# A change to a kernel

A Trainium2 kernel in raw Bass. Each change is traced through the code before it is run; then its result is given, and at the end why.

## The inputs

From the reference program:

~~~python
kernel_name = 'mk_adj_resnorm_d1_adj_r2_5933f7'
_drawn_inputs = setup_inputs
def setup_inputs(seed: int=0):
    np.random.seed(seed)
    _w = jnp.asarray
    def _rec_inputs():
        import jax
        import jax.numpy as jnp
        _gk = jax.random.key(seed)
        x = -0.0001538 + 1 * jax.random.normal(jax.random.fold_in(_gk, 1), (8, 1024, 384), jnp.float32)
        _a = jax.random.bernoulli(jax.random.fold_in(_gk, 2), 0.0078125, (8, 1024, 1024))
        _a = jnp.logical_or(_a, jnp.eye(1024, dtype=bool))
        adj = _a
        return (x, adj)
    x, adj = _rec_inputs()
    def _L0_gnn_setup():
        import jax, jax.numpy as jnp
        import numpy as np
        B, S, H = (4, 1024, 384)
        NUM_HEADS = 6
        HEAD_SIZE = H // NUM_HEADS
        NEG = -9000000000000000.0
        def _heads(x):
            b, s, _ = x.shape
            return x.reshape(b, s, NUM_HEADS, HEAD_SIZE).transpose(0, 2, 1, 3)
        key = jax.random.key(seed)
        ks = jax.random.split(key, 10)
        seq_inputs = jax.random.normal(ks[0], (B, S, H), dtype=jnp.float32)
        gm = jax.random.randint(ks[1], (B, S, S), 0, 2) > 0
        graph_mask = gm | jnp.eye(S, dtype=bool)[None]
        sc = 1.0 / np.sqrt(H)
        Wq = jax.random.normal(ks[2], (H, H), dtype=jnp.float32) * sc
        bq = jnp.zeros((H,), dtype=jnp.float32)
        Wk = jax.random.normal(ks[3], (H, H), dtype=jnp.float32) * sc
        bk = jnp.zeros((H,), dtype=jnp.float32)
        Wv = jax.random.normal(ks[4], (H, H), dtype=jnp.float32) * sc
        bv = jnp.zeros((H,), dtype=jnp.float32)
        Wf = jax.random.normal(ks[5], (H, H), dtype=jnp.float32) * sc
        bf = jnp.zeros((H,), dtype=jnp.float32)
        return {'seq_inputs': seq_inputs, 'Wq': Wq, 'bq': bq, 'Wk': Wk, 'bk': bk, 'Wv': Wv, 'bv': bv, 'Wf': Wf, 'bf': bf, 'graph_mask': graph_mask}
    _L0_gnn_all = _L0_gnn_setup()
    _L0_gnn_in = {k: v for k, v in _L0_gnn_all.items() if k in ('Wq', 'bq', 'Wk', 'bk', 'Wv', 'bv', 'Wf', 'bf')}
    del _L0_gnn_all
    return {'x': x, 'adj': adj, 'L0_gnn_Wq': _L0_gnn_in['Wq'], 'L0_gnn_bq': _L0_gnn_in['bq'], 'L0_gnn_Wk': _L0_gnn_in['Wk'], 'L0_gnn_bk': _L0_gnn_in['bk'], 'L0_gnn_Wv': _L0_gnn_in['Wv'], 'L0_gnn_bv': _L0_gnn_in['bv'], 'L0_gnn_Wf': _L0_gnn_in['Wf'], 'L0_gnn_bf': _L0_gnn_in['bf']}
def setup_inputs(seed=0):
    import zlib
    import numpy as np
    out = dict(_drawn_inputs(seed))
    spreads = {'L0_gnn_bq': (0.0, 0.1),
     'L0_gnn_bk': (0.0, 0.1),
     'L0_gnn_bv': (0.0, 0.1),
     'L0_gnn_bf': (0.0, 0.1)}
    factors = {}
    for name, (base, spread) in spreads.items():
        noise = np.random.default_rng([zlib.crc32(name.encode()), seed]).standard_normal(out[name].shape)
        drawn = base * np.exp(spread * noise) if base else spread * noise
        out[name] = jnp.asarray(drawn.astype(out[name].dtype))
    for name, factor in factors.items():
        out[name] = (out[name] * factor).astype(out[name].dtype)
    return out
~~~

## The kernel

This version passes the check below. Parts that the changes do not touch are left out, as marked.

~~~python
from contextlib import ExitStack
import concourse.bass as bass
from concourse import mybir
F32 = mybir.dt.float32
F32R = mybir.dt.float32r
BF16 = mybir.dt.bfloat16
I32 = mybir.dt.int32
U16 = mybir.dt.uint16
U8 = mybir.dt.uint8
ALU = mybir.AluOpType
ACT = mybir.ActivationFunctionType
P = 128
HALF = 512
BIG = 2.0 ** 53
EPS = 1e-5
HUGE = 3.0e38
HEADS = 6
ROOT_MAGIC = 0x5F3759DF
NEWTON_STEPS = 3
ROOT_OPS = 4 * NEWTON_STEPS + 2
STEPS = 48
AHEAD = 11
PARTS = ("before", "first", "loop", "last", "after")
JOBS = ([(25, 1, ("x", 0)), (25, 1, ("x", 1)), (26, 1, ("x", 2)), (26, 1, ("x", 3)),
         (28, 1, ("x", 4)), (28, 1, ("x", 5)), (29, 1, ("x", 6)), (29, 1, ("x", 7)),
         (31, 1, ("k", 0, 0)), (32, 1, ("k", 0, 1)), (35, 1, ("k", 1, 0)), (37, 1, ("k", 1, 1)),
         (12, 0, ("k", 2, 0)), (15, 0, ("k", 2, 1)),
         (33, 1, ("q", 0)), (41, 1, ("q", 1)), (1, 0, ("q", 2)), (9, 0, ("q", 3)), (17, 0, ("q", 4)), (24, 0, ("q", 5)),
         (44, 1, ("v", 0)), (45, 1, ("v", 1)), (47, 1, ("v", 2)), (0, 0, ("v", 3)), (2, 0, ("v", 4)),
         (3, 0, ("v", 5)), (4, 0, ("v", 6)), (5, 0, ("v", 7))]
        + [(s, -1, ("p", n)) for n, s in enumerate((7, 8, 10, 11, 16, 19, 20, 21))]
        + [(46, 1, ("n", 0))] + [(8 * blk - 2, 0, ("n", blk)) for blk in range(1, 6)])
EXTRAS = ([(s, -1, ("load res", g)) for g, s in enumerate((1, 1, 12, 15))]
          + [(s, -1, ("residual", g)) for g, s in enumerate((4, 5, 14, 17))]
          + [(s, -1, ("root", g)) for g, s in enumerate((9, 12, 20, 22))]
          + [(s, -1, ("normalise", g)) for g, s in enumerate((10, 13, 21, 23))]
          + [(s, -1, ("store", g)) for g, s in enumerate((10, 13, 21, 23))]
          + [(s, 1, ("load x", g)) for g, s in enumerate((12, 12, 25, 26))]
          + [(s, 1, ("load adj", c)) for c, s in enumerate((27, 32, 35, 41))]
          + [(s, 1, ("mask", n)) for n, s in enumerate((30, 31, 33, 34, 39, 40, 43, 44))]
          + [(39, 1, ("turn adj", 0)), (47, 1, ("turn adj", 1))])
def in_batch(step):
    return step // STEPS, step % STEPS
def slot(s):
    def at(kind, step):
        db, t = in_batch(step)
        return (kind, db, t)
    def block_at(kind, first, *more):
        db, t = in_batch(s - first)
        return [(kind, db, (t // 8,) + more)] if t % 8 == 0 else []
    events = [at("seed", s + 1), ("scores", 0, s), ("exp", 0, s), at("max", s + AHEAD)]
    events += block_at("split", -3)
    events += block_at("sums", 10)
    events += [at("mix", s - 2)]
    events += block_at("raw", 9)
    events += [(job[0], db, job) for where, db, job in JOBS if where == s]
    for chunk in range(4):
        events += block_at("inverse", 11 + chunk, chunk)
    events += block_at("context", 14)
    events += block_at("context parts", 15)
    events += [at("add", s - 1)] if (s - 1) % 8 else []
    events += [(job[0], db, job) for where, db, job in EXTRAS if where == s]
    return events
def part(name):
    kept = {"before": (1,), "first": (0, 1), "loop": (-1, 0, 1), "last": (-1, 0), "after": (-1,)}[name]
    events = [e for s in range(STEPS) for e in slot(s) if e[1] in kept]
    if name == "before":
        for w, ahead_of in ((1, "k"), (0, "q"), (2, "v")):
            at = [e[0] for e in events].index(ahead_of)
            events.insert(at, ("weight", 1, w))
        events.append(("weight", 1, 3))
    return events
MISC = ("x", "k", "q", "v", "p", "n", "sums")
COUNTS = {"misc": MISC, "split job": ("x", "k", "q"), "seed": ("seed",), "scores": ("scores",), "exp": ("exp",),
# ... lines 75 to 79 left out
    def __init__(self, batches):
        self.batches = batches
        self.seen = {}
        parts = [("before", -1), ("first", 0)] + [("loop", b) for b in range(1, batches - 1)]
        for name, b in parts + [("last", batches - 1), ("after", batches)]:
            for kind, db, what in part(name):
                names = [n for n, kinds in COUNTS.items() if kind in kinds]
                if kind in ("load x", "load res", "store", "turn adj"):
                    names.append((kind, what[1] % 2))
                for n in names:
                    numbers = self.seen.setdefault(n, {})
                    numbers[(b + db, kind, what)] = len(numbers) + 1
    def through(self, at, counted, kind, db, what, preset=0):
        reg, b = at
        numbers = self.seen[counted]
        if reg is None:
            return numbers.get((b + db, kind, what), 0) + preset
        counts = [numbers.get((c + b + db, kind, what), 0) + preset for c in range(self.batches - 2)]
        stride = counts[1] - counts[0]
        assert counts == [counts[0] + c * stride for c in range(self.batches - 2)] and counts[0] > 0
        return reg * stride + counts[0]
def graph_attention(nc, x, adj, wq, bq, wk, bk, wv, bv, wf, bf, out):
    BATCH, S, H = x.shape
    FT = H // P
    TT = S // P
    HS = H // HEADS
    assert (S, H, HS, FT) == (1024, 384, 64, 3)
    SCALE = -1.0 / 8.0
# ... lines 108 to 111 left out
    with ExitStack() as ctx:
        def sb(name, shape, dt):
            return ctx.enter_context(nc.sbuf_tensor(name, shape, dt))
        def ps(name, shape):
            return ctx.enter_context(nc.psum_tensor(name, shape, F32))
        def sem(name):
            return ctx.enter_context(nc.semaphore(name))
        weight_hi = sb("weight_hi", [P, 4, FT, H], F32R)
        weight_lo = sb("weight_lo", [P, 4, FT, H], F32R)
        xt_hi = sb("xt_hi", [P, FT, S], F32R)
        xt_lo = sb("xt_lo", [P, FT, S], F32R)
        k_hi = sb("k_hi", [P, 3, S], F32R)
        k_lo = sb("k_lo", [P, 3, S], F32R)
        q_hi = sb("q_hi", [P, 3, HALF], F32R)
        q_lo = sb("q_lo", [P, 3, HALF], F32R)
        v_all = sb("v_all", [P, TT, H], F32)
        max_cols = sb("max_cols", [P, 4, P], F32R)
        max_rows = sb("max_rows", [P, 2, HALF], F32R)
        prob = sb("prob", [P, 4, 2, HALF], F32)
        prob_sum = sb("prob_sum", [P, 2, HALF], F32)
        x_in = sb("x_in", [P, 2, 2, H], F32)
        res = sb("res", [P, 2, 2, H], F32)
        adj_in = sb("adj_in", [P, 2, S], U8)
        mask = sb("mask", [P, TT, S], BF16)
        adj_t = sb("adj_t", [P, 4, S], U16)
        raw = sb("raw", [P, HALF], F32)
        inv_rows = sb("inv_rows", [P, HALF], F32)
        context = sb("context", [P, 2, 3, S], F32R)
        ident = sb("ident", [P, P], F32)
        ident_r = sb("ident_r", [P, P], F32R)
        minus_ones = sb("minus_ones", [P, P], F32R)
        ones = sb("ones", [P, HS], F32)
# ... lines 144 to 147 left out
        bv_rows = sb("bv_rows", [P, H], F32)
# ... lines 149 to 154 left out
        shift = sb("shift", [P, 2, 2], F32)
        score_ps = ps("score_ps", [P, 2, 2, HALF])
        max_ps = ps("max_ps", [P, 2, HALF])
        context_ps = ps("context_ps", [P, HALF])
        misc_ps = ps("misc_ps", [P, HALF])
        context_hi, context_lo = context[:, 0], context[:, 1]
        prob_flat = prob[:].rearrange("p a b c -> p (a b c)")
        res_flat = res[:].rearrange("p a b c -> p (a b c)")
        weight_raw = [flat[:, n * FT * H:(n + 1) * FT * H].rearrange("p (t h) -> p t h", t=FT)
                      for flat, n in ((prob_flat, 0), (prob_flat, 1), (prob_flat, 2), (res_flat, 0))]
        adj_t_bytes = adj_t[:].bitcast(U8).rearrange("p c (q e) -> p c q e", e=2)
        weights_in = [sem(f"weights_in{w}") for w in range(4)]
        qk_biases_in = sem("qk_biases_in")
# ... lines 168 to 170 left out
        weights_done = sem("weights_done")
        bits_set = sem("bits_set")
# ... lines 173 to 194 left out
        job_done = sem("job_done")
        hi_done = sem("hi_done")
        job_out = sem("job_out")
# ... lines 198 to 207 left out
        def through(at, counted, kind, db, what, preset=0):
            return order.through(at, counted, kind, db, what, preset)
        def step_through(at, kind, db, step):
            more, t = in_batch(step)
            return order.through(at, kind, kind, db + more, t)
        def block_through(at, kind, db, blk, *more):
            back, blk = blk // 6, blk % 6
            return order.through(at, kind, kind, db + back, (blk,) + more)
        def misc_before(at, kind, db, what):
            return through(at, "misc", kind, db, what) + (-1)
        def added_through(at, db, step):
            return step_through(at, "add", db, step + 1 if step % 8 == 0 else step)
        def run(engine, body):
            body("before", (None, -1))
            body("first", (None, 0))
            with engine.Fori(0, BATCH - 2) as c:
                body("loop", (c, 1))
            body("last", (None, BATCH - 1))
            body("after", (None, BATCH))
        def batch_index(at, db):
            reg, b = at
            return b + db if reg is None else reg + (b + db)
        block = ctx.enter_context(nc.Block())
        @block.sync
        def _(sp):
            def load_weight(w, src):
                sp.dma_start(weight_raw[w], src.rearrange("(t p) n -> p t n", p=P)).then_inc(weights_in[w], 16)
            def load_rest():
                load_weight(0, wq)
                for n, bias in enumerate((bq, bk)):
                    sp.dma_start(bias_raw[:, n, :], bias.rearrange("(t p) -> p t", p=P),
                                 allow_slow_non_contiguous=True).then_inc(qk_biases_in, 16)
                load_weight(2, wv)
                load_weight(3, wf)
                sp.dma_start(bv_rows[:], bv.partition_broadcast(P)).then_inc(vf_biases_in, 16)
                sp.dma_start(bf_rows[:], bf.partition_broadcast(P)).then_inc(vf_biases_in, 16)
            def body(name, at):
                if name == "first":
                    sp.wait_ge(weights_done, 4)
                for kind, db, what in part(name):
                    if kind == "load x":
                        g = what[1]
                        b = batch_index(at, db)
                        if g >= 2:
                            sp.wait_ge(job_done, through(at, "misc", "x", db, ("x", 2 * g - 3)))
                        else:
                            sp.wait_ge(job_done, through(at, "misc", "x", db - 1, ("x", 2 * g + 5)))
                        sp.sem_inc(sp_waited, 1)
                        sp.dma_start(x_in[:, g % 2], x_pairs[b, :, g]).then_inc(x_loaded[g % 2], 16)
                        if name == "before" and g == 1:
                            load_rest()
                    elif kind == "load res":
                        g = what[1]
                        b = batch_index(at, db)
                        before = (db, ("store", g - 2)) if g >= 2 else (db - 1, ("store", g + 2))
                        sp.wait_ge(stored[g % 2], through(at, ("store", g % 2), "store", *before, preset=1) * 16)
                        sp.sem_inc(sp_waited, 1)
                        sp.dma_start(res[:, g % 2], x_pairs[b, :, g]).then_inc(res_loaded[g % 2], 16)
                    elif kind == "store":
                        g = what[1]
                        b = batch_index(at, db)
                        sp.wait_ge(normalised, through(at, "normalise", kind="normalise", db=db,
                                                       what=("normalise", g)) * 2)
                        sp.sem_inc(sp_waited, 1)
                        sp.dma_start(out_pairs[b, :, g], res[:, g % 2]).then_inc(stored[g % 2], 16)
                    elif kind == "load adj":
                        c = what[1]
                        b = batch_index(at, db)
                        before = (db, ("mask", 2 * c - 1)) if c else (db - 1, ("mask", 7))
                        sp.wait_ge(mask_done, through(at, "mask", "mask", *before))
                        sp.sem_inc(sp_waited, 1)
                        sp.dma_start(adj_in[:], adj_pairs[b, :, c]).then_inc(adj_loaded, 16)
                    elif kind == "turn adj":
                        half = what[1]
                        b = batch_index(at, db)
                        sp.wait_ge(seeded, step_through(at, "seed", db - 1, 39 + 8 * half))
                        sp.sem_inc(sp_waited, 1)
                        for n in range(4 * half, 4 * half + 4):
                            rows = adj_pairs[b, :, n // 2, n % 2].bitcast(U16)
                            sp.dma_start_transpose(adj_t[:, :, n * P:(n + 1) * P], rows).then_inc(adj_turned[half], 16)
# ... lines 288 to 294 left out
        def _(pe):
            def three_products(dst, pieces):
                for t, (left_hi, left_lo, right_hi, right_lo) in enumerate(pieces):
                    pe.matmul(dst, left_hi, right_hi, start=(t == 0), stop=False)
                    pe.matmul(dst, left_hi, right_lo, start=False, stop=False)
                    last = pe.matmul(dst, left_lo, right_hi, start=False, stop=(t == FT - 1))
                return last
            def scores(at, db, t):
                blk, kt = t // 8, t % 8
                pair = blk // 2
                keys = slice(kt * P, (kt + 1) * P)
                pe.wait_ge(seeded, step_through(at, "seed", db, t))
                if kt == 0:
                    more, n = (db, blk)
                    pe.wait_ge(job_out, through(at, "misc", "n", more, ("n", n)))
                rows = [slice(0, 64), slice(64, P)]
                for k_part, q_part in ((k_hi, q_hi), (k_hi, q_lo), (k_lo, q_hi)):
                    for head in range(2):
                        pe.matmul(score_ps[:, t % 2, head], k_part[rows[head], pair, keys],
                                  q_part[rows[head], blk % 3, :], start=False, stop=False, skip_group_check=True)
                for head in range(2):
                    last = pe.matmul(score_ps[:, t % 2, head], minus_ones[rows[head], :],
                                     max_rows[rows[head], blk % 2, :], start=False, stop=True, skip_group_check=True)
                last.then_inc(scores_done, 1)
            def max_scores(at, db, m):
                blk, qt, half = m // 8, m % 8 // 2, m % 2
                pair = blk // 2
                pe.wait_ge(max_done, step_through(at, "max", db, m - 1))
                if m % 8 == 0:
                    pe.wait_ge(job_out, through(at, "misc", "q", db, ("q", blk)))
                for head in range(2):
                    rows = slice(64 * head, 64 * head + 64)
                    last = pe.matmul(max_ps[:, head], q_hi[rows, blk % 3, qt * P:(qt + 1) * P],
                                     k_hi[rows, pair, half * HALF:(half + 1) * HALF], start=True, stop=True)
                last.then_inc(max_scores_done, 1)
            def mix(at, db, u):
                blk, kt = u // 8, u % 8
                pe.wait_ge(exp_done, step_through(at, "exp", db, u))
                if kt == 0:
                    pe.wait_ge(raw_done, block_through(at, "raw", db, blk - 1))
                if blk == 0:
                    pe.wait_ge(job_out, through(at, "misc", "v", db, ("v", kt)))
                for head in range(2):
                    col = (2 * (blk // 2) + head) * HS
                    last = pe.matmul(context_ps[64 * head:64 * head + 64, :], v_all[:, kt, col:col + HS],
                                     prob[:, u % 4, head], start=(kt == 0), stop=(kt == 7))
                last.then_inc(mixed, 1)
            def body(name, at):
                for kind, db, what in part(name):
                    if kind == "weight" and what == 1:
                        pe.wait_ge(weights_done, 1)
                        ramp = weight_hi[:, 1].rearrange("p t h -> p (t h)")[:, 0:HALF]
                        for step in range(2):
                            for head in range(2):
                                pe.matmul(score_ps[:, step, head], weight_hi[:, 1, 0, 0:P], ramp, start=True,
                                          stop=True).then_inc(bits_set, 1)
                    elif kind == "weight":
                        pe.wait_ge(weights_done, through(at, "weight", "weight", db, what))
                    elif kind == "scores":
                        scores(at, db, what)
                    elif kind == "max":
                        max_scores(at, db, what)
                    elif kind == "mix":
                        mix(at, db, what)
                    elif kind in MISC:
                        pe.wait_ge(job_out, misc_before(at, kind, db, what))
                    if kind == "sums":
                        blk = what[0]
                        pe.wait_ge(added, step_through(at, "add", db, 8 * blk + 7))
                        for head in range(2):
                            last = pe.matmul(misc_ps[64 * head:64 * head + 64, :], ones[:], prob_sum[:, head],
                                             start=True, stop=True)
                        last.then_inc(job_done, 1)
                    elif kind == "n":
                        blk = what[1]
                        pe.wait_ge(low_split, block_through(at, "split", db, blk))
                        for qt in range(4):
                            last = pe.matmul(misc_ps[:, qt * P:(qt + 1) * P], max_cols[:, qt, :], ident_r[:],
                                             start=True, stop=True)
                        last.then_inc(job_done, 1)
                    elif kind == "x":
                        n = what[1]
                        pe.wait_ge(x_loaded[n // 2 % 2],
                                   through(at, ("load x", n // 2 % 2), "load x", db, ("load x", n // 2)) * 16)
                        for t in range(FT):
                            last = pe.transpose(misc_ps[:, t * P:(t + 1) * P],
                                                x_in[:, n // 2 % 2, n % 2, t * P:(t + 1) * P], ident[:])
                        last.then_inc(job_done, 1)
                    elif kind in ("k", "q"):
                        w, pair, piece = (1, what[1], what[2]) if kind == "k" else (0, what[1] // 2, what[1] % 2)
                        feat = slice(pair * P, (pair + 1) * P)
                        tok = slice(piece * HALF, (piece + 1) * HALF)
                        three_products(misc_ps[:], [
                            (weight_hi[:, w, t, feat], weight_lo[:, w, t, feat], xt_hi[:, t, tok], xt_lo[:, t, tok])
                            for t in range(FT)]).then_inc(job_done, 1)
                    elif kind == "v":
                        tok = slice(what[1] * P, (what[1] + 1) * P)
                        three_products(misc_ps[:, 0:H], [
                            (xt_hi[:, t, tok], xt_lo[:, t, tok], weight_hi[:, 2, t, :], weight_lo[:, 2, t, :])
                            for t in range(FT)]).then_inc(job_done, 1)
                    elif kind == "p":
                        n = what[1]
                        if n % 4 == 0:
                            pe.wait_ge(context_lo_done, block_through(at, "context parts", db, 4 + n // 4))
                        tok = slice(n * P, (n + 1) * P)
                        three_products(misc_ps[:, 0:H], [
                            (context_hi[:, t, tok], context_lo[:, t, tok], weight_hi[:, 3, t, :],
                             weight_lo[:, 3, t, :]) for t in range(FT)]).then_inc(job_done, 1)
            pe.wait_ge(consts_done, 3)
            run(pe, body)
        @block.scalar
        def _(act):
            def body(name, at):
                if name == "first":
                    act.wait_ge(weights_done, 4)
                for kind, db, what in part(name):
                    if kind == "weight":
                        act.wait_ge(weights_in[what], 16)
                        nc.scalar.activation(weight_hi[:, what], weight_raw[what], ACT.Copy,
                                             scale=SCALE if what == 0 else 1.0).then_inc(weights_hi_done, 1)
                        if what == 1:
                            act.wait_ge(bias_scaled, 2)
                    elif kind == "seed":
# ... lines 418 to 420 left out
                        if name == "before" and t == 0:
                            act.wait_ge(bits_set, 4)
                        if t % 8 == 0 and blk < 2:
                            act.wait_ge(adj_turned[half], through(at, ("turn adj", half), "turn adj", db,
                                                                  ("turn adj", half)) * 64)
                        act.wait_ge(exp_done, step_through(at, "exp", db, t - 2))
                        rows = adj_t_bytes[:, kt // 2, half * HALF:(half + 1) * HALF, kt % 2]
                        nc.scalar.activation(score_ps[:, t % 2], rows.unsqueeze(1).to_broadcast([P, 2, HALF]),
                                             ACT.Identity, scale=-BIG, bias=big[:]).then_inc(seeded, 1)
                    elif kind == "exp":
                        t = what
                        act.wait_ge(scores_done, step_through(at, "scores", db, t))
                        act.wait_ge(mixed, step_through(at, "mix", db, t - 4))
                        act.wait_ge(added, added_through(at, db, t - 4))
                        nc.scalar.activation(prob[:, t % 4], score_ps[:, t % 2], ACT.Exp,
                                             scale=-1.0).then_inc(exp_done, 1)
                    elif kind == "raw":
                        blk = what[0]
                        act.wait_ge(mixed, step_through(at, "mix", db, 8 * blk + 7))
                        act.wait_ge(context_lo_done, block_through(at, "context parts", db, blk - 1))
                        nc.scalar.activation(raw[:], context_ps[:], ACT.Copy).then_inc(raw_done, 1)
                    elif kind == "sums":
                        blk = what[0]
                        act.wait_ge(job_done, through(at, "misc", kind, db, what))
                        act.wait_ge(context_done, block_through(at, "context", db, blk - 1))
                        nc.scalar.activation(inv_rows[:], misc_ps[:], ACT.Copy).then_inc(job_out, 1)
                    elif kind == "n":
                        blk = what[1]
                        act.wait_ge(job_done, through(at, "misc", kind, db, what))
                        nc.scalar.activation(max_rows[:, blk % 2], misc_ps[:], ACT.Copy).then_inc(job_out, 1)
                    elif kind == "x":
                        n = what[1]
                        act.wait_ge(job_done, through(at, "misc", kind, db, what))
                        src = misc_ps[:, 0:H].rearrange("p (t q) -> p t q", t=FT)
                        nc.scalar.activation(xt_hi[:, :, n * P:(n + 1) * P], src, ACT.Copy).then_inc(hi_done, 1)
                    elif kind in ("k", "q"):
                        act.wait_ge(job_done, through(at, "misc", kind, db, what))
                        if kind == "k":
                            dst, bias = k_hi[:, what[1], what[2] * HALF:(what[2] + 1) * HALF], bias_qk[:, 1, what[1]:what[1] + 1]
                        else:
                            dst, bias = q_hi[:, what[1] % 3], bias_qk[:, 0, what[1] // 2:what[1] // 2 + 1]
                        nc.scalar.activation(dst, misc_ps[:], ACT.Identity, bias=bias).then_inc(hi_done, 1)
                    elif kind == "context parts":
                        blk = what[0]
                        pair, half = blk // 2, blk % 2
                        act.wait_ge(context_done, block_through(at, "context", db, blk))
                        if pair == 0:
                            act.wait_ge(job_done, through(at, "misc", "p", db - 1, ("p", 4 * half + 3)))
                        nc.scalar.activation(context_hi[:, pair, half * HALF:(half + 1) * HALF], raw[:],
                                             ACT.Copy).then_inc(context_hi_done, 1)
                    elif kind == "normalise":
                        g = what[1]
                        act.wait_ge(root_ops, through(at, "root", "root", db, ("root", g)) * ROOT_OPS)
                        for tile in range(2):
                            nc.scalar.activation(res[:, g % 2, tile], res[:, g % 2, tile], ACT.Identity,
                                                 scale=inv_dev[:, g % 2, tile:tile + 1],
                                                 bias=shift[:, g % 2, tile:tile + 1]).then_inc(normalised, 1)
            act.wait_ge(consts_done, 3)
            run(act, body)
        @block.vector
        def _(dve):
            def split_job(at, kind, db, what, dst, hi, src, bias):
                dve.wait_ge(hi_done, through(at, "split job", kind, db, what))
                if bias is None:
                    nc.vector.tensor_tensor(dst, src, hi, ALU.subtract).then_inc(job_out, 1)
                else:
                    nc.vector.scalar_tensor_tensor(out=dst, in0=src, scalar=bias, in1=hi, op0=ALU.add,
                                                   op1=ALU.subtract).then_inc(job_out, 1)
            def body(name, at):
                for kind, db, what in part(name):
                    if kind == "weight":
                        dve.wait_ge(weights_hi_done, through(at, "weight", kind, db, what))
                        nc.vector.scalar_tensor_tensor(out=weight_lo[:, what], in0=weight_raw[what],
                                                       scalar=SCALE if what == 0 else 1.0, in1=weight_hi[:, what],
                                                       op0=ALU.mult, op1=ALU.subtract).then_inc(weights_done, 1)
                    elif kind == "max":
                        m = what
                        blk, qt, half = m // 8, m % 8 // 2, m % 2
                        tile = 4 * (blk % 2) + qt
                        if blk < 2 and half == 0:
                            dve.wait_ge(mask_done, through(at, "mask", "mask", db, ("mask", tile)))
                        dve.wait_ge(max_scores_done, step_through(at, "max", db, m))
                        if half:
                            dve.wait_ge(max_done, step_through(at, "max", db, m - 1))
                        dve.sem_inc(dve_waited, 1)
                        for head in range(2):
                            so_far = low_halves[:, blk % 2, 0, qt, head:head + 1] if half else HUGE
                            last = nc.vector.tensor_tensor_reduce(
                                max_ps[:, head], max_ps[:, head], mask[:, tile, half * HALF:(half + 1) * HALF], 1.0,
                                so_far, ALU.add, ALU.min, low_halves[:, blk % 2, half, qt, head:head + 1])
                        last.then_inc(max_done, 1)
                    elif kind == "x":
                        n = what[1]
                        tok = slice(n * P, (n + 1) * P)
                        src = misc_ps[:, 0:H].rearrange("p (t q) -> p t q", t=FT)
                        split_job(at, kind, db, what, xt_lo[:, :, tok], xt_hi[:, :, tok], src, None)
                    elif kind == "k":
                        pair, piece = what[1:]
                        cols = slice(piece * HALF, (piece + 1) * HALF)
                        split_job(at, kind, db, what, k_lo[:, pair, cols], k_hi[:, pair, cols], misc_ps[:],
                                  bias_qk[:, 1, pair:pair + 1])
                    elif kind == "q":
                        blk = what[1]
                        split_job(at, kind, db, what, q_lo[:, blk % 3], q_hi[:, blk % 3], misc_ps[:],
                                  bias_qk[:, 0, blk // 2:blk // 2 + 1])
                    elif kind == "p":
                        n = what[1]
                        g, tile = n // 2, n % 2
                        rows = res[:, g % 2, tile]
                        done = through(at, "p", kind, db, what)
                        dve.wait_ge(job_done, through(at, "misc", kind, db, what))
                        dve.wait_ge(res_done, through(at, "residual", "residual", db, ("residual", g)))
                        nc.vector.tensor_tensor(rows, misc_ps[:, 0:H], rows, ALU.add).then_inc(job_out, 1)
                        dve.wait_ge(job_out, through(at, "misc", kind, db, what))
                        nc.vector.bn_stats(stats[:, tile, :], rows).then_inc(stats_done, 1)
                        dve.wait_ge(stats_done, done)
                        dve.sem_inc(dve_waited, 1)
                        nc.vector.bn_aggr(mean_var[:, g % 2, tile, :], stats[:, tile, :]).then_inc(mean_done, 1)
                        if tile == 1:
                            pairs_done = through(at, "root", "root", db, ("root", g))
                            dve.wait_ge(mean_done, done)
                            nc.vector.tensor_scalar(var_eps[:, g % 2], mean_var[:, g % 2, :, 1], EPS, None,
                                                    ALU.add).then_inc(var_done, 1)
                            dve.wait_ge(var_done, pairs_done)
                            nc.vector.tensor_scalar(inv_dev[:, g % 2].bitcast(I32), var_eps[:, g % 2].bitcast(I32), -0.5,
                                                    float(ROOT_MAGIC), ALU.mult, ALU.add).then_inc(guess_done, 1)
                    elif kind == "inverse":
                        blk, chunk = what
                        cols = slice(chunk * P, (chunk + 1) * P)
                        if chunk == 0:
                            dve.wait_ge(job_out, through(at, "misc", "sums", db, (blk,)))
                        nc.vector.reciprocal(inv_rows[:, cols], inv_rows[:, cols]).then_inc(inverted, 1)
                    elif kind == "v":
                        dve.wait_ge(job_done, through(at, "misc", kind, db, what))
                        nc.vector.tensor_tensor(v_all[:, what[1]], misc_ps[:, 0:H], bv_rows[:],
                                                ALU.add).then_inc(job_out, 1)
            dve.wait_ge(qk_biases_in, 32)
            nc.vector.tensor_scalar(bias_qk[:, 0, :], bias_raw[:, 0, :], SCALE, None, ALU.mult).then_inc(bias_scaled, 1)
            nc.vector.tensor_copy(bias_qk[:, 1, :], bias_raw[:, 1, :]).then_inc(bias_scaled, 1)
            dve.wait_ge(bias_scaled, 2)
            dve.wait_ge(vf_biases_in, 32)
            run(dve, body)
        @block.gpsimd
        def _(pool):
            def body(name, at):
                for kind, db, what in part(name):
                    if kind == "add":
                        t = what
                        blk = t // 8
                        pool.wait_ge(exp_done, step_through(at, "exp", db, t))
                        if t % 8 == 1:
                            pool.wait_ge(job_done, through(at, "misc", "sums", db + (blk - 1) // 6, ((blk - 1) % 6,)))
                            left = prob[:, (t - 1) % 4]
                        else:
                            pool.wait_ge(added, step_through(at, "add", db, t - 1))
                            left = prob_sum[:]
                        nc.gpsimd.tensor_tensor(prob_sum[:], left, prob[:, t % 4], ALU.add).then_inc(added, 1)
                    elif kind == "mask":
                        n = what[1]
                        pool.wait_ge(adj_loaded, through(at, "load adj", "load adj", db, ("load adj", n // 2)) * 16)
                        pool.wait_ge(max_done, step_through(at, "max", db - 1, 32 + 8 * (n // 4) + 2 * (n % 4) + 1))
                        pool.sem_inc(pool_waited, 1)
                        nc.gpsimd.tensor_scalar(
# ... lines 584 to 650 left out
_INS = ["x", "adj", "L0_gnn_Wq", "L0_gnn_bq", "L0_gnn_Wk", "L0_gnn_bk", "L0_gnn_Wv", "L0_gnn_bv", "L0_gnn_Wf",
        "L0_gnn_bf"]
def kernel(**inputs):
# ... lines 654 to 658 left out
    for name in _INS:
        a = _np.ascontiguousarray(inputs[name])
        arrays[f"in_{name}_dram"] = a
        args.append(nc.dram_tensor(f"in_{name}_dram", a.shape, mybir.dt.from_np(a.dtype), kind="ExternalInput").ap())
    out = nc.dram_tensor("out_0_dram", inputs["x"].shape, F32, kind="ExternalOutput").ap()
# ... lines 664 to 666 left out
~~~

## The check

Each version is built for the chip and then run in the instruction-level simulator with its race detector on. The run must end, and the outputs must be finite and agree with the reference within bounds. A version can fail by a data race, a semaphore race, a deadlock, NaN or inf, wrong values, a read of memory that it has not written, or a refusal by the build. The simulator fills memory that was never written with NaN and refuses most reads of bytes that still belong to an earlier tile. The race detector takes semaphore waits and drains, with what follows from them, as order. Queue order serves between TensorE's matmuls and transposes, except in the row-tile case below; on another engine it does not order a compute instruction's write after an earlier compute instruction's read, whatever the distance. It also counts as data races, when nothing orders them, two engines on one PSUM bank and 32-partition quadrant, reads included; two matmuls from different row tiles of one tiling mode into one bank and quadrant; and two Pool instructions in which different Q7 cores both read or both write the same 16 partitions, the cores being counted from each operand's start partition. A wait on an engine's compute instruction covers its earlier compute instructions. Most reads of SBUF or PSUM bytes last written under another tensor's name are refused, padding included.

## Change 1, to the kernel above

~~~diff
--- before.py
+++ after.py
@@ -19,51 +19,56 @@
 NEWTON_STEPS = 3
 ROOT_OPS = 4 * NEWTON_STEPS + 2
 STEPS = 48
-AHEAD = 11
+SLOTS = 24
+AHEAD = 12
 PARTS = ("before", "first", "loop", "last", "after")
-JOBS = ([(25, 1, ("x", 0)), (25, 1, ("x", 1)), (26, 1, ("x", 2)), (26, 1, ("x", 3)),
-         (28, 1, ("x", 4)), (28, 1, ("x", 5)), (29, 1, ("x", 6)), (29, 1, ("x", 7)),
-         (31, 1, ("k", 0, 0)), (32, 1, ("k", 0, 1)), (35, 1, ("k", 1, 0)), (37, 1, ("k", 1, 1)),
-         (12, 0, ("k", 2, 0)), (15, 0, ("k", 2, 1)),
-         (33, 1, ("q", 0)), (41, 1, ("q", 1)), (1, 0, ("q", 2)), (9, 0, ("q", 3)), (17, 0, ("q", 4)), (24, 0, ("q", 5)),
-         (44, 1, ("v", 0)), (45, 1, ("v", 1)), (47, 1, ("v", 2)), (0, 0, ("v", 3)), (2, 0, ("v", 4)),
-         (3, 0, ("v", 5)), (4, 0, ("v", 6)), (5, 0, ("v", 7))]
-        + [(s, -1, ("p", n)) for n, s in enumerate((7, 8, 10, 11, 16, 19, 20, 21))]
-        + [(46, 1, ("n", 0))] + [(8 * blk - 2, 0, ("n", blk)) for blk in range(1, 6)])
-EXTRAS = ([(s, -1, ("load res", g)) for g, s in enumerate((1, 1, 12, 15))]
-          + [(s, -1, ("residual", g)) for g, s in enumerate((4, 5, 14, 17))]
-          + [(s, -1, ("root", g)) for g, s in enumerate((9, 12, 20, 22))]
-          + [(s, -1, ("normalise", g)) for g, s in enumerate((10, 13, 21, 23))]
-          + [(s, -1, ("store", g)) for g, s in enumerate((10, 13, 21, 23))]
-          + [(s, 1, ("load x", g)) for g, s in enumerate((12, 12, 25, 26))]
-          + [(s, 1, ("load adj", c)) for c, s in enumerate((27, 32, 35, 41))]
-          + [(s, 1, ("mask", n)) for n, s in enumerate((30, 31, 33, 34, 39, 40, 43, 44))]
-          + [(39, 1, ("turn adj", 0)), (47, 1, ("turn adj", 1))])
+EARLY = {0: [(0, ("q", 2))], 2: [(0, ("v", 6))], 3: [(0, ("n", 1))], 4: [(0, ("q", 3))], 6: [(-1, ("p", 3))],
+         7: [(0, ("n", 2))], 8: [(0, ("q", 4))], 11: [(0, ("n", 3))], 12: [(1, ("x", 0))],
+         14: [(1, ("x", 4))], 15: [(0, ("n", 4))], 16: [(1, ("k", 0, 1))], 18: [(1, ("k", 1, 1))],
+         19: [(0, ("n", 5))], 20: [(1, ("q", 1))], 22: [(1, ("v", 1))], 23: [(1, ("n", 0))]}
+LATE = {0: [(0, ("v", 4))], 1: [(0, ("v", 5))], 2: [(-1, ("p", 0))], 3: [(0, ("v", 7))], 4: [(-1, ("p", 1))],
+        5: [(-1, ("p", 2))], 6: [(0, ("k", 2, 0))], 7: [(0, ("k", 2, 1))], 8: [(-1, ("p", 4))], 9: [(-1, ("p", 5))],
+        10: [(-1, ("p", 6))], 11: [(-1, ("p", 7)), (0, ("q", 5))], 12: [(1, ("x", 1)), (1, ("x", 2))],
+        13: [(1, ("x", 3))], 14: [(1, ("x", 5)), (1, ("k", 0, 0))], 15: [(1, ("x", 6)), (1, ("x", 7))],
+        16: [(1, ("q", 0))], 17: [(1, ("k", 1, 0))], 21: [(1, ("v", 0))], 22: [(1, ("v", 2))], 23: [(1, ("v", 3))]}
+EXTRAS = ([(s, -1, ("load res", g)) for g, s in enumerate((0, 0, 7, 9))]
+          + [(s, -1, ("residual", g)) for g, s in enumerate((1, 2, 8, 10))]
+          + [(s, -1, ("root", g)) for g, s in enumerate((5, 7, 10, 12))]
+          + [(s, -1, ("normalise", g)) for g, s in enumerate((6, 8, 11, 13))]
+          + [(s, -1, ("store", g)) for g, s in enumerate((6, 8, 11, 13))]
+          + [(s, 1, ("load x", g)) for g, s in enumerate((6, 6, 12, 13))]
+          + [(s, 1, ("load adj", c)) for c, s in enumerate((10, 13, 16, 19))]
+          + [(s, 1, ("mask", n)) for n, s in enumerate((11, 12, 14, 15, 17, 18, 20, 21))]
+          + [(19, 1, ("turn adj", 0)), (23, 1, ("turn adj", 1))])
 def in_batch(step):
     return step // STEPS, step % STEPS
 def slot(s):
+    t = 2 * s
     def at(kind, step):
         db, t = in_batch(step)
         return (kind, db, t)
     def block_at(kind, first, *more):
-        db, t = in_batch(s - first)
-        return [(kind, db, (t // 8,) + more)] if t % 8 == 0 else []
-    events = [at("seed", s + 1), ("scores", 0, s), ("exp", 0, s), at("max", s + AHEAD)]
-    events += block_at("split", -3)
-    events += block_at("sums", 10)
-    events += [at("mix", s - 2)]
-    events += block_at("raw", 9)
-    events += [(job[0], db, job) for where, db, job in JOBS if where == s]
+        db, n = (s - first) // SLOTS, (s - first) % SLOTS
+        return [(kind, db, (n // 4,) + more)] if n % 4 == 0 else []
+    def jobs(table):
+        return [(job[0], db, job) for db, job in table.get(s, [])]
+    events = [at("max", t + AHEAD), ("scores", 0, t), ("scores", 0, t + 1), at("max", t + 1 + AHEAD)]
+    events += [("exp", 0, t), at("seed", t + 2)]
+    events += block_at("sums", 5)
+    events += block_at("context parts", 8)
+    events += [("exp", 0, t + 1)] + jobs(EARLY) + [at("seed", t + 3), at("mix", t - 2), at("mix", t - 1)]
+    events += block_at("raw", 4)
+    events += jobs(LATE)
+    events += block_at("split", -2)
     for chunk in range(4):
-        events += block_at("inverse", 11 + chunk, chunk)
-    events += block_at("context", 14)
-    events += block_at("context parts", 15)
-    events += [at("add", s - 1)] if (s - 1) % 8 else []
+        events += block_at("inverse", 6 + chunk // 2, chunk)
+    events += [at("add", u) for u in (t - 2, t - 1) if u % 8]
+    events += block_at("context", 7)
     events += [(job[0], db, job) for where, db, job in EXTRAS if where == s]
     return events
 def part(name):
     kept = {"before": (1,), "first": (0, 1), "loop": (-1, 0, 1), "last": (-1, 0), "after": (-1,)}[name]
-    events = [e for s in range(STEPS) for e in slot(s) if e[1] in kept]
+    events = [e for s in range(SLOTS) for e in slot(s) if e[1] in kept]
     if name == "before":
         for w, ahead_of in ((1, "k"), (0, "q"), (2, "v")):
             at = [e[0] for e in events].index(ahead_of)
@@ -158,6 +163,7 @@
         context_ps = ps("context_ps", [P, HALF])
         misc_ps = ps("misc_ps", [P, HALF])
         context_hi, context_lo = context[:, 0], context[:, 1]
+        spare_ps = [misc_ps[:], context_ps[:], score_ps[:, 1, 0], score_ps[:, 1, 1]]
         prob_flat = prob[:].rearrange("p a b c -> p (a b c)")
         res_flat = res[:].rearrange("p a b c -> p (a b c)")
         weight_raw = [flat[:, n * FT * H:(n + 1) * FT * H].rearrange("p (t h) -> p t h", t=FT)
@@ -213,8 +219,16 @@
         def block_through(at, kind, db, blk, *more):
             back, blk = blk // 6, blk % 6
             return order.through(at, kind, kind, db + back, (blk,) + more)
-        def misc_before(at, kind, db, what):
-            return through(at, "misc", kind, db, what) + (-1)
+        def spread_jobs(name, at, kind, db, what):
+            return name == "before" and (kind != "v" or what[1] < 3) and kind != "n"
+        def job_bank(name, at, kind, db, what):
+            if spread_jobs(name, at, kind, db, what):
+                return spare_ps[(through(at, "misc", kind, db, what) - 1) % 4]
+            return misc_ps[:]
+        def bank_free(name, at, kind, db, what):
+            back = 4 if spread_jobs(name, at, kind, db, what) else 1
+            count = through(at, "misc", kind, db, what)
+            return max(count - back, 0) if name == "before" else count + (-back)
         def added_through(at, db, step):
             return step_through(at, "add", db, step + 1 if step % 8 == 0 else step)
         def run(engine, body):
@@ -341,14 +355,7 @@
                 last.then_inc(mixed, 1)
             def body(name, at):
                 for kind, db, what in part(name):
-                    if kind == "weight" and what == 1:
-                        pe.wait_ge(weights_done, 1)
-                        ramp = weight_hi[:, 1].rearrange("p t h -> p (t h)")[:, 0:HALF]
-                        for step in range(2):
-                            for head in range(2):
-                                pe.matmul(score_ps[:, step, head], weight_hi[:, 1, 0, 0:P], ramp, start=True,
-                                          stop=True).then_inc(bits_set, 1)
-                    elif kind == "weight":
+                    if kind == "weight":
                         pe.wait_ge(weights_done, through(at, "weight", "weight", db, what))
                     elif kind == "scores":
                         scores(at, db, what)
@@ -357,19 +364,26 @@
                     elif kind == "mix":
                         mix(at, db, what)
                     elif kind in MISC:
-                        pe.wait_ge(job_out, misc_before(at, kind, db, what))
+                        pe.wait_ge(job_out, bank_free(name, at, kind, db, what))
+                        bank = job_bank(name, at, kind, db, what)
                     if kind == "sums":
                         blk = what[0]
                         pe.wait_ge(added, step_through(at, "add", db, 8 * blk + 7))
                         for head in range(2):
-                            last = pe.matmul(misc_ps[64 * head:64 * head + 64, :], ones[:], prob_sum[:, head],
+                            last = pe.matmul(bank[64 * head:64 * head + 64, :], ones[:], prob_sum[:, head],
                                              start=True, stop=True)
                         last.then_inc(job_done, 1)
                     elif kind == "n":
                         blk = what[1]
+                        if name == "before":
+                            ramp = weight_hi[:, 1].rearrange("p t h -> p (t h)")[:, 0:HALF]
+                            for step in range(2):
+                                for head in range(2):
+                                    pe.matmul(score_ps[:, step, head], weight_hi[:, 1, 0, 0:P], ramp, start=True,
+                                              stop=True).then_inc(bits_set, 1)
                         pe.wait_ge(low_split, block_through(at, "split", db, blk))
                         for qt in range(4):
-                            last = pe.matmul(misc_ps[:, qt * P:(qt + 1) * P], max_cols[:, qt, :], ident_r[:],
+                            last = pe.matmul(bank[:, qt * P:(qt + 1) * P], max_cols[:, qt, :], ident_r[:],
                                              start=True, stop=True)
                         last.then_inc(job_done, 1)
                     elif kind == "x":
@@ -377,19 +391,23 @@
                         pe.wait_ge(x_loaded[n // 2 % 2],
                                    through(at, ("load x", n // 2 % 2), "load x", db, ("load x", n // 2)) * 16)
                         for t in range(FT):
-                            last = pe.transpose(misc_ps[:, t * P:(t + 1) * P],
+                            last = pe.transpose(bank[:, t * P:(t + 1) * P],
                                                 x_in[:, n // 2 % 2, n % 2, t * P:(t + 1) * P], ident[:])
                         last.then_inc(job_done, 1)
                     elif kind in ("k", "q"):
                         w, pair, piece = (1, what[1], what[2]) if kind == "k" else (0, what[1] // 2, what[1] % 2)
+                        if name == "before":
+                            pe.wait_ge(job_out, through(at, "misc", "x", db, ("x", 4 * piece + 3)))
                         feat = slice(pair * P, (pair + 1) * P)
                         tok = slice(piece * HALF, (piece + 1) * HALF)
-                        three_products(misc_ps[:], [
+                        three_products(bank, [
                             (weight_hi[:, w, t, feat], weight_lo[:, w, t, feat], xt_hi[:, t, tok], xt_lo[:, t, tok])
                             for t in range(FT)]).then_inc(job_done, 1)
                     elif kind == "v":
                         tok = slice(what[1] * P, (what[1] + 1) * P)
-                        three_products(misc_ps[:, 0:H], [
+                        if name == "before":
+                            pe.wait_ge(job_out, through(at, "misc", "x", db, ("x", what[1])))
+                        three_products(bank[:, 0:H], [
                             (xt_hi[:, t, tok], xt_lo[:, t, tok], weight_hi[:, 2, t, :], weight_lo[:, 2, t, :])
                             for t in range(FT)]).then_inc(job_done, 1)
                     elif kind == "p":
@@ -397,7 +415,7 @@
                         if n % 4 == 0:
                             pe.wait_ge(context_lo_done, block_through(at, "context parts", db, 4 + n // 4))
                         tok = slice(n * P, (n + 1) * P)
-                        three_products(misc_ps[:, 0:H], [
+                        three_products(bank[:, 0:H], [
                             (context_hi[:, t, tok], context_lo[:, t, tok], weight_hi[:, 3, t, :],
                              weight_lo[:, 3, t, :]) for t in range(FT)]).then_inc(job_done, 1)
             pe.wait_ge(consts_done, 3)
@@ -451,7 +469,7 @@
                     elif kind == "x":
                         n = what[1]
                         act.wait_ge(job_done, through(at, "misc", kind, db, what))
-                        src = misc_ps[:, 0:H].rearrange("p (t q) -> p t q", t=FT)
+                        src = job_bank(name, at, kind, db, what)[:, 0:H].rearrange("p (t q) -> p t q", t=FT)
                         nc.scalar.activation(xt_hi[:, :, n * P:(n + 1) * P], src, ACT.Copy).then_inc(hi_done, 1)
                     elif kind in ("k", "q"):
                         act.wait_ge(job_done, through(at, "misc", kind, db, what))
@@ -459,7 +477,8 @@
                             dst, bias = k_hi[:, what[1], what[2] * HALF:(what[2] + 1) * HALF], bias_qk[:, 1, what[1]:what[1] + 1]
                         else:
                             dst, bias = q_hi[:, what[1] % 3], bias_qk[:, 0, what[1] // 2:what[1] // 2 + 1]
-                        nc.scalar.activation(dst, misc_ps[:], ACT.Identity, bias=bias).then_inc(hi_done, 1)
+                        nc.scalar.activation(dst, job_bank(name, at, kind, db, what), ACT.Identity,
+                                             bias=bias).then_inc(hi_done, 1)
                     elif kind == "context parts":
                         blk = what[0]
                         pair, half = blk // 2, blk % 2
@@ -512,16 +531,16 @@
                     elif kind == "x":
                         n = what[1]
                         tok = slice(n * P, (n + 1) * P)
-                        src = misc_ps[:, 0:H].rearrange("p (t q) -> p t q", t=FT)
+                        src = job_bank(name, at, kind, db, what)[:, 0:H].rearrange("p (t q) -> p t q", t=FT)
                         split_job(at, kind, db, what, xt_lo[:, :, tok], xt_hi[:, :, tok], src, None)
                     elif kind == "k":
                         pair, piece = what[1:]
                         cols = slice(piece * HALF, (piece + 1) * HALF)
-                        split_job(at, kind, db, what, k_lo[:, pair, cols], k_hi[:, pair, cols], misc_ps[:],
+                        split_job(at, kind, db, what, k_lo[:, pair, cols], k_hi[:, pair, cols], job_bank(name, at, kind, db, what),
                                   bias_qk[:, 1, pair:pair + 1])
                     elif kind == "q":
                         blk = what[1]
-                        split_job(at, kind, db, what, q_lo[:, blk % 3], q_hi[:, blk % 3], misc_ps[:],
+                        split_job(at, kind, db, what, q_lo[:, blk % 3], q_hi[:, blk % 3], job_bank(name, at, kind, db, what),
                                   bias_qk[:, 0, blk // 2:blk // 2 + 1])
                     elif kind == "p":
                         n = what[1]
@@ -552,8 +571,8 @@
                         nc.vector.reciprocal(inv_rows[:, cols], inv_rows[:, cols]).then_inc(inverted, 1)
                     elif kind == "v":
                         dve.wait_ge(job_done, through(at, "misc", kind, db, what))
-                        nc.vector.tensor_tensor(v_all[:, what[1]], misc_ps[:, 0:H], bv_rows[:],
-                                                ALU.add).then_inc(job_out, 1)
+                        nc.vector.tensor_tensor(v_all[:, what[1]], job_bank(name, at, kind, db, what)[:, 0:H],
+                                                bv_rows[:], ALU.add).then_inc(job_out, 1)
             dve.wait_ge(qk_biases_in, 32)
             nc.vector.tensor_scalar(bias_qk[:, 0, :], bias_raw[:, 0, :], SCALE, None, ALU.mult).then_inc(bias_scaled, 1)
             nc.vector.tensor_copy(bias_qk[:, 1, :], bias_raw[:, 1, :]).then_inc(bias_scaled, 1)
~~~

### Trace

1. The diff in order.
 - Constants: `SLOTS = 24`, `AHEAD = 12`. JOBS becomes EARLY/LATE tables; EXTRAS gets new slots. This moves every job on misc_ps, the DMAs, masks and roots.
 - `slot(s)`: two steps per slot, t = 2s, in a new order. `part` loops over 24 slots.
 - `spare_ps`: misc_ps, context_ps, score_ps[:,1,0], score_ps[:,1,1].
 - `misc_before` becomes `spread_jobs`, `job_bank`, `bank_free` (job_out).
 - PE: the ramp matmuls (bits_set) move from weight 1 to job n of "before"; `bank` replaces misc_ps; k, q, v gain job_out waits on x.
 - ACT and DVE read `job_bank` for x, k, q, v.

2. Job numbers in "before" (db 1 only): x0=1, x1=2, x2=3, x3=4, x4=5, x5=6, k00=7, x6=8, x7=9, k01=10, q0=11, k10=12, k11=13, q1=14, v0=15, v1=16, v2=17, n0=18, v3=19. Banks are (number-1)%4 up to 17, and misc_ps for n0 and v3. `bank_free` gives max(number-4, 0) up to 17, then 17 for n0 and 18 for v3. Job 5 (x4) reuses misc_ps after job_out >= 1, the DVE split of x0. That split waited `hi_done`, so ACT's read of the same bank is over too. The increments of jobs 1 to 17 all come from DVE, in order, so the count names one job.

3. Does a product read xt before its x jobs land, with four jobs open? k00 (7) has only job_out >= 3 from the bank wait. The added wait names x3 = 4, and tokens 0..511 are x0..x3. k01 waits x7 = 9, q0 x3, q1 x7, v0..v3 x0..x3. The xt operands are covered.

4. Weights: `index` puts weight 1 ahead of k00, weight 0 ahead of q0, weight 2 ahead of v0, weight 3 last, numbers 1 to 4. PE waits each by number. ACT and DVE walk the same list, so no engine meets them in another order. SP issues load_rest after load x 1 with no earlier blocking wait.

5. Ramp against the spare banks. It runs at n0, after job_out >= 17, so every reader of score_ps[:,1] and context_ps is done. It writes 512 columns of all four score banks with `start=True`, so the bits are set again after spare jobs that may have set only 384 columns. Could ACT's seed 0 precede n0 and deadlock? In slot 23 ACT waits bits_set 4; PE needs max 10, max 11 (DVE) and job_out 17 (DVE v2, slot 22), none of them behind seed 0. ACT passes, writes seed 0, then copies n0. v3 uses misc_ps after job_out 18. First mix into context_ps is slot 1 of "first", later in PE order than that wait of 17.

6. Max pipeline: m = 8b is issued at slot 4b-6. q2 for m=16 at slot 2 is EARLY 0; q3, slot 6, EARLY 4; q4, slot 10, EARLY 8; q5, slot 14, LATE 11; q0, slot 18, LATE 16; q1, slot 22, EARLY 20. Pair 2 keys at LATE 6 and 7 precede q4. Every wait names a job already issued on PE.

7. q ring of three: q3 at EARLY 4 replaces q0 after scores 0..7 (slots 0..3); q4 at 8 after 8..15; q5 at LATE 11 after scores 22, 23 of that same slot; q0 at 16 after 24..31; q1 at 20 after 32..39. ACT writes only after job_done of the later PE job, which covers those reads. Next-batch k00 at LATE 14 follows scores 15 (slot 7); k10 at LATE 17 follows scores 31 (slot 15); x0 at EARLY 12 follows q5 at LATE 11.

8. Row maxima: split b is at slot 4b-2, max 8b+7 at slot 4b-3. n b is at 4b-1, scores 8b at 4b. n2 overwrites max_rows[0] at EARLY 7, after scores 7 at slot 3. Is `low_halves` overwritten by block b+2 before split b reads it? The max of b+2 waits job_out of q(b+2), and n b always precedes that job: n1 3 / q3 4; n2 7 / q4 8; n3 EARLY 11 / q5 LATE 11; n4 15 / q0 16; n5 19 / q1 20; n0 23 / q2 0. n b waited low_split, so this closes. The split body and its max_cols wait are left out.

9. Seeds and exp: slot s orders exp t, seed t+2, exp t+1, seed t+3 on ACT; each seed waits exp of t-2. scores t+1 need a seed from slot s-1. exp t needs mix t-4 and add t-4 (or t-3), both in slot s-1. Trips: s=0 takes zero counts in "first"; s=11 (t=22) needs mix 18, slot 10; s=23 needs mix 42, slot 22.

10. v_all of the next batch: v0 at LATE 21, mix 40 earlier in slot 21; v1 at EARLY 22, mix 41 slot 21; v2 at LATE 22, mix 42 ahead; v3 at LATE 23, mix 43 slot 22; v4 at LATE 0 after mix 44 (slot 23). First reads: mix 4, 5 at slot 3 and 6, 7 at slot 4, with v7 at LATE 3. DVE's job_done wait covers the old mixes.

11. Sums and context: block b adds its last at slot 4b+4, sums 4b+5, inverse 4b+6 and 4b+7, context 4b+7, parts 4b+8, raw 4b+4. raw b waits parts b-1, also slot 4b+4 but earlier in it. The add of step 8b+1 waits sums b-1, both in slot 4b+1, on different engines with no return edge. Parts 0 (slot 8) wait p3 (EARLY 6); parts 1 (slot 12) wait p7 (LATE 11). p0 (LATE 2) waits parts 4 (slot 0); p4 (LATE 8) waits parts 5 (slot 4).

12. Is there a cycle through the result rows? DVE p4 at LATE 8 waits residual 2, at the end of Pool's slot 8. Pool needs adds 14, 15 (exp of slot 7) and load res 2 (slot 7), behind store 0 and normalise 0 (slot 6), root 0 (slot 5), p1 (LATE 4). p6 at LATE 10 waits residual 3 (slot 10), from load 9, store and normalise 1 (8), root 1 (7), p3 (EARLY 6). Pool add 17 needs sums 1 in slot 9, whose bank needs p4 out, in turn slot 8. None of these edges closes a cycle.

13. Masks and loads: mask 0 (slot 11) waits max 33 (slot 10); mask 3 (15) max 39 (13); mask 7 (21) max 47 (17). Max 48 at slot 18 and 56 at slot 22 find masks 0 and 4 from 11 and 17. load adj 1 (13) waits mask 1 (12). Turn adj 0 (19) waits seed 39 (18), turn adj 1 (23) seed 47 (22).

14. `through` asserts a constant stride. For a misc job of db 1 seen from the next part, all db -1 misc jobs must precede it. The last is p7 at LATE 11, the first db 1 job x0 at EARLY 12. For mixes and adds, db -1 steps 46 and 47 sit in slot 0; for context, block 5 in slot 3, ahead of block 4 in slot 23. The strides hold. `bank_free` uses max only on ints, and count + (-1) for the loop.

15. Weighing: no printed line yields an unordered access, a cycle or an uncovered read. The riskiest new access is the ramp and the later seeds over score_ps[:,1], just used as spare banks; `bank_free` at n0, job_out >= 17, closes it with bits_set. The residue is hidden waits for split, context and root under the new order. The forecast is a pass.

Verdict before the run: it passes the check (chance of passing: 85 in 100).

### Result

The version passed the check. It also gave the right result on a Trainium2 chip.

## Why change 1 passed

A near version failed with a data race:

~~~text
RaceCondition: Single-core race (core 0)
WRITE(xt_hi) without proper synchronization with prior op READ(xt_hi) which is PE instruction #34, but this WRITE is only synchronized with PE instructions through #30.
Prior Instruction I-409 :  PE Matmult wait:S[job_out]>=6 out=[dt.float32@context_ps_set:[[512, 128], [1, 512]]] in=[dt.float32r@xt_hi_set+512:[[3072, 128], [1, 512]], dt.float32r@weight_hi_set+1152:[[4608, 128], [1, 128]]] start_tensor_calc=True stop_tensor_calc=False tile_size=(128, 128) tile_position=(0, 0) 
[cut]
~~~

From that version to this one:

~~~diff
--- before.py
+++ after.py
@@ -56,4 +56,5 @@
     events += [("exp", 0, t), at("seed", t + 2)]
     events += block_at("sums", 5)
+    events += block_at("context parts", 8)
     events += [("exp", 0, t + 1)] + jobs(EARLY) + [at("seed", t + 3), at("mix", t - 2), at("mix", t - 1)]
     events += block_at("raw", 4)
@@ -64,5 +65,4 @@
     events += [at("add", u) for u in (t - 2, t - 1) if u % 8]
     events += block_at("context", 7)
-    events += block_at("context parts", 8)
     events += [(job[0], db, job) for where, db, job in EXTRAS if where == s]
     return events
@@ -397,4 +397,6 @@
                     elif kind in ("k", "q"):
                         w, pair, piece = (1, what[1], what[2]) if kind == "k" else (0, what[1] // 2, what[1] % 2)
+                        if name == "before":
+                            pe.wait_ge(job_out, through(at, "misc", "x", db, ("x", 4 * piece + 3)))
                         feat = slice(pair * P, (pair + 1) * P)
                         tok = slice(piece * HALF, (piece + 1) * HALF)
@@ -404,4 +406,6 @@
                     elif kind == "v":
                         tok = slice(what[1] * P, (what[1] + 1) * P)
+                        if name == "before":
+                            pe.wait_ge(job_out, through(at, "misc", "x", db, ("x", what[1])))
                         three_products(bank[:, 0:H], [
                             (xt_hi[:, t, tok], xt_lo[:, t, tok], weight_hi[:, 2, t, :], weight_lo[:, 2, t, :])
~~~

The easiest place to break was a product job reading `xt_hi` and `xt_lo` before its x jobs had written them. Four banks now let four jobs be open, so the bank wait names only the job four places back. For k01, job 10, that is `job_out` >= 6, which is x5. It reads tokens 512 to 1023, which x4 to x7 write; x6 is job 8 and x7 is job 9.

The message shows this pair's read: `wait:S[job_out]>=6`, `xt_hi_set+512`, `weight_hi_set+1152` (weight 1, pair 0) and `context_ps_set`, bank (10-1)%4 = 1. The write is not named. Six x jobs of 3 transposes, k00's 9 matmuls and x6's 3 make 30; x7 ends at 33 and k01 starts at 34. A write ordered "through #30" is thus likely ACT's x6 copy.

`pe.wait_ge(job_out, through(at, "misc", "x", db, ("x", 4 * piece + 3)))` raises the waits to 9 for k01 and 4 for k00. The DVE split behind each count first waited for `hi_done`, so both halves are written. The old kernel's `misc_before` waited for every earlier job.

The deciding rule comes from the checker's description and the message: a cross-engine read and write need a semaphore order. The skill pages also call engines unsynchronized. The fixed version was correct on the chip.

The trace in hindsight. Step 3 decided it: it asked whether a product reads xt before its x jobs land, found k00 with only `job_out` >= 3, and named x3 = 4 and x7 = 9 as the closing counts. That is the fault the message reports. Step 2's job numbers agree with the message's `job_out` >= 6 for job 10. The diff from the near version also moves `block_at("context parts", 8)`, which has no part in this race. At the end of the slot, ACT would have met raw b, which waits for the `context_lo_done` of parts b-1, before issuing parts b-1 itself, a likely deadlock that the race report came ahead of. Step 11 checked the repaired order.



Steps 8, 11 and 15 rest partly on left-out split, context and root lines. The pass settles those doubts for the simulator, and the chip run gave the right result. Step 15 ranked the ramp as the riskiest access; the near version's run shows the xt reads broke first.

To carry over. When a job chain behind one bank is spread over several, the bank wait drops from the previous job to the job N back. Check for each job whether its SBUF operands were covered only by the old serial wait, and compare the new count with the number of the last job that writes them.
